# A change to a kernel

A Trainium2 kernel in raw Bass. Each change is traced through the code before it is run; then its result is given, and at the end why.

## The inputs

From the reference program:

~~~python
kernel_name = 'mk_gnn_resnorm_d4_gnn_r32_8f9b25'
~~~

The reference program's inputs, by name, type and shape:

~~~text
x: float32 [50000, 128]
src: int32 [25000]
dst: int32 [25000]
edge_attr_16: float32 [25000, 16]
L0_gnn_W_neigh: float32 [256, 128]
L0_gnn_b_neigh: float32 [128]
L1_gnn_W1: float32 [128, 128]
L1_gnn_W2: float32 [128, 128]
L2_gnn_Wl: float32 [512, 128]
L2_gnn_bl: float32 [512]
L2_gnn_Wr: float32 [512, 128]
L2_gnn_br: float32 [512]
L2_gnn_We: float32 [512, 16]
L2_gnn_att: float32 [4, 128]
L2_gnn_conv_bias: float32 [128]
L2_gnn_g1: float32 [128]
L2_gnn_beta1: float32 [128]
L2_gnn_W1: float32 [256, 128]
L2_gnn_b1: float32 [256]
L2_gnn_W2: float32 [128, 256]
L2_gnn_b2: float32 [128]
L2_gnn_g2: float32 [128]
L2_gnn_beta2: float32 [128]
L3_gnn_W1: float32 [128, 128]
L3_gnn_att_src1: float32 [2, 64]
L3_gnn_att_dst1: float32 [2, 64]
L3_gnn_b1: float32 [128]
L3_gnn_Wsk1: float32 [128, 128]
L3_gnn_bsk1: float32 [128]
L3_gnn_W2: float32 [128, 128]
L3_gnn_att_src2: float32 [2, 64]
L3_gnn_att_dst2: float32 [2, 64]
L3_gnn_b2: float32 [128]
L3_gnn_Wsk2: float32 [128, 128]
L3_gnn_bsk2: float32 [128]
~~~

## The kernel

This version passes the check below. Parts that the changes do not touch are left out, as marked.

~~~python
from contextlib import ExitStack
import numpy as np
import concourse.bass as bass
from concourse import mybir
F32, I32, F16, BF16, U16 = mybir.dt.float32, mybir.dt.int32, mybir.dt.float16, mybir.dt.bfloat16, mybir.dt.uint16
ALU, ACT, AX = mybir.AluOpType, mybir.ActivationFunctionType, mybir.AxisListType
P = 128
D = 128
NODES, EDGES = 50000, 25000
GB = 4
BLOCK = P * GB
SLOT = 4
NB = SLOT * -(-NODES // (SLOT * BLOCK))
NPAD = NB * BLOCK
GC, SLOTS = 7, 4
TURN = GC * SLOTS
J = TURN * -(-EDGES // (P * TURN))
EPAD = P * J
TURNS = J // TURN
ROW = D + 4
HEADS, HD = 4, 4 * D
ATT_IN = 16
WD = 2 + ATT_IN
WS = 2
LOW = 256
HIGH = NPAD // LOW
BIG = 1.0e30
GCN_BETA = (float(np.log(np.float32(1.5))), float(np.log(np.float32(1.25))))
# ... lines 29 to 40 stand in the diff
assert NPAD % LOW == 0 and HIGH <= LOW and J % TURN == 0
assert NPAD % TILE == 0 and TILES % TILE_TURN == 0 and EPAD % TILE == 0 and EQ <= P and J == 2 * EQ and STEPS <= 512
class Phase:
    def __init__(self, nc, name, freed=""):
        self.nc, self.name, self.stack, self.sems = nc, name, ExitStack(), []
# ... lines 46 to 50 left out
    def sb(self, name, shape, dt=F32):
        return self.stack.enter_context(self.nc.sbuf_tensor(f"{self.name}_{name}", shape, dt))
    def ps(self, name, shape, dt=F32):
        return self.stack.enter_context(self.nc.psum_tensor(f"{self.name}_{name}", shape, dt))
# ... lines 55 to 67 left out
def slot_sems(ph, name, slots=SLOT):
    sems = Slots(ph.sem(f"{name}{s}") for s in range(slots))
    if name in ph.freed_names:
        sems.base = 1
        ph.freed.append(sems)
    return sems
def done(engine, sems, turn, s, per_turn=1):
    engine.wait_ge(sems[s], (turn + 1) * per_turn + sems.base)
def free(engine, sems, turn, s, per_turn=1):
    assert sems.base == 1
    engine.wait_ge(sems[s], turn * per_turn + 1)
def bank_free(engine, sems, turn, s, per_turn=1, banks=1):
# ... lines 80 to 89 left out
def constants(nc, keep, stack):
    def sb(name, shape, dt=F32):
        return stack.enter_context(nc.sbuf_tensor(name, shape, dt))
    keep.ident, keep.ones = sb("ident", [P, P]), sb("ones", [P, P])
    keep.ident_h, keep.ones_h = sb("ident_h", [P, P], F16), sb("ones_h", [P, P], F16)
    keep.tri_h, keep.iota_h = sb("tri_h", [P, P], F16), sb("iota_h", [P, LOW], F16)
    keep.ones_b, keep.ident_b = sb("ones_b", [P, P], BF16), sb("ident_b", [P, P], BF16)
    keep.eps, keep.minus_half, keep.minus_one = (sb(n, [P, GB]) for n in ("eps", "minus_half", "minus_one"))
    keep.node_of, keep.from_one, keep.chunk_no = sb("node_of", [P, TILE]), sb("from_one", [P, STEPS]), sb("chunk_no", [P, 2])
    with Phase(nc, "const") as ph:
        node_i, from_one_i, chunk_i = ph.sb("node_i", [P, TILE], I32), ph.sb("from_one_i", [P, STEPS], I32), ph.sb("chunk_i", [P, 2], I32)
        iota_i, filled, iota_done = ph.sb("iota_i", [P, LOW], I32), ph.sem("filled"), ph.sem("iota_done")
        shaped = ph.sem("shaped")
        with nc.Block() as block:
            @block.gpsimd
            def _(pool):
                pool.memset(keep.ident[:, :], 0.0).then_inc(filled, 1)
                pool.memset(keep.ones[:, :], 1.0).then_inc(filled, 1)
                pool.memset(keep.ones_h[:, :], 1.0).then_inc(filled, 1)
                pool.iota(iota_i[:, :], [[1, LOW]], base=0, channel_multiplier=0).then_inc(iota_done, 1)
                pool.iota(node_i[:, :], [[1, 2], [2, P]], base=0, channel_multiplier=0).then_inc(iota_done, 1)
                pool.iota(from_one_i[:, :], [[1, STEPS]], base=1, channel_multiplier=0).then_inc(iota_done, 1)
# ... lines 112 to 131 left out
def sort_pass(nc, keep, name, words, digits, high, load, target):
    with Phase(nc, name, freed="written") as ph:
# ... lines 134 to 159 left out
        scattered, written = slot_sems(ph, "scattered", SLOTS), slot_sems(ph, "written", SLOTS)
# ... lines 161 to 260 left out
def load_edges(nc, src, dst, attr):
    def load(block, ph, pay, loaded):
        ends = ph.sb("ends", [P, 2, J], I32)
        ends_in = ph.sem("ends_in")
        n = 16 if attr is not None else 0
        @block.sync
        def _(sp):
            keys = (dst, src) if attr is not None else (src, dst)
            for i, a in enumerate(keys):
                sp.dma_start(ends[:, i, :], a.rearrange("(p j) -> p j", p=P)).then_inc(ends_in, 16)
            if attr is not None:
                sp.dma_start(pay[:, :, 2:2 + ATT_IN], attr.rearrange("(p j) a -> p j a", p=P)).then_inc(loaded, 16)
        @block.gpsimd
        def _(pool):
            pool.wait_ge(ends_in, 32)
            pool.tensor_copy(pay[:, :, 0], ends[:, 0, :]).then_inc(loaded, 1)
            pool.tensor_copy(pay[:, :, 1], ends[:, 1, :]).then_inc(loaded, 1)
        return n + 2
    return load
def load_sorted(rows):
    def load(block, ph, pay, loaded):
        @block.sync
        def _(sp):
            sp.dma_start(pay[:, :, :], rows.rearrange("(p j) w -> p j w", p=P)).then_inc(loaded, 16)
        return 16
    return load
# ... lines 287 to 295 left out
def edge_tables(nc, keep, name, rows, words, stack, full):
    e = Edges()
    def sb(n, shape, dt=F32):
        return stack.enter_context(nc.sbuf_tensor(f"{name}_{n}", shape, dt))
# ... lines 300 to 315 left out
    with Phase(nc, name + "t") as ph:
        pay, key = ph.sb("pay", [P, J, words]), ph.sb("key", [P, J])
        after, before = ph.sb("after", [P, 1]), ph.sb("before", [P, 1])
# ... lines 319 to 326 left out
        with nc.Block() as block, nc.allow_non_contiguous_dma(reason="one word of an edge's payload"):
# ... lines 328 to 385 left out
            def _(pe):
                pe.wait_ge(diag_ready, 2)
                pe.matmul(spread[:, :, :], keep.ones[:, :], diag[:, :, :], start=True, stop=True).then_inc(spread_done, 1)
# ... lines 389 to 427 left out
class Places:
# ... lines 429 to 434 left out
    def wait(self, place):
        self.engine.wait_ge(self.sem, self.first + place)
def edge_sum(nc, keep, name, e, agg, prepare, table=None, fetched=0):
    out_width = agg.shape[1]
    with Phase(nc, name, freed="written") as ph:
# ... lines 440 to 445 left out
        gathered = slot_sems(ph, "gathered", SLOTS)
        scattered, written = slot_sems(ph, "scattered", SLOTS), slot_sems(ph, "written", SLOTS)
        step, summed = ph.sem("step"), ph.sem("summed")
        carried, fix_in, fix_done, fix_out = ph.sem("carried"), ph.sem("fix_in"), ph.sem("fix_done"), ph.sem("fix_out")
        with nc.Block() as block:
# ... lines 451 to 509 left out
            def _(dve):
# ... lines 511 to 514 left out
                with dve.Fori(0, TURNS) as turn:
                    count = Places(dve, step, turn * per_turn)
                    for s in range(SLOTS):
# ... lines 518 to 521 left out
                        def add_before(k, ready):
                            before = msg[:, s, k - 1, 0:D] if k else msg[:, (s - 1) % SLOTS, GC - 1, 0:D]
                            count.wait(max(ready, add_before.last))
# ... lines 525 to 529 left out
                        count.wait(count.n)
# ... lines 531 to 540 left out
def walk_tables(nc, keep, name, rows, words, stack):
    e = Edges()
    def sb(n, shape, dt=F32):
        return stack.enter_context(nc.sbuf_tensor(f"{name}_{n}", shape, dt))
    e.other_i, e.krel = sb("other_i", [P, J], I32), sb("krel", [P, STEPS])
    e.table, e.close = sb("table", [1, BATCHES, WORDS], U16), sb("close", [1, TILES], U16)
    with Phase(nc, name + "w") as ph:
# ... lines 548 to 551 left out
        begun, opened = ph.sb("begun", [EQ, 2, STEPS], BF16), ph.sb("opened", [EQ, 2, TILES], BF16)
        chosen, tile_off = ph.sb("chosen", [EQ, 2, STEPS], BF16), ph.sb("tile_off", [P, STEPS])
        chunk_i, tile_i = ph.sb("chunk_i", [1, BATCHES, STEPB], I32), ph.sb("tile_i", [1, BATCHES, STEPB], I32)
        bank_i, four_i = ph.sb("bank_i", [1, BATCHES, STEPB], I32), ph.sb("four_i", [1, BATCHES, STEPB], I32)
        begun_ps, opened_ps = ph.ps("begun_ps", [P, 512]), ph.ps("opened_ps", [P, 512])
        high_ps, low_ps, other_ps = ph.ps("high_ps", [P, 512]), ph.ps("low_ps", [P, 512]), ph.ps("other_ps", [P, 2, TILE])
        loaded, chain, marked, counted = ph.sem("loaded"), ph.sem("chain"), ph.sem("marked"), ph.sem("counted")
        picked, keyed, turned = ph.sem("picked"), ph.sem("keyed"), ph.sem("turned")
        with nc.Block() as block:
# ... lines 561 to 568 left out
            def _(dve):
# ... lines 570 to 572 left out
                link(dve.tensor_scalar(high_i[:, :], key_i[:, :], LOW.bit_length() - 1, None, ALU.logical_shift_right))
# ... lines 574 to 577 left out
                for h in range(2):
                    dve.tensor_scalar(begun[:, h, :], keep.from_one[0:EQ, :], starts[:, h:h + 1], None, ALU.is_ge)\
                        .then_inc(marked, 1)
                for h in range(2):
                    dve.tensor_scalar(opened[:, h, :], keep.from_one[0:EQ, 0:TILES], seen[:, h:h + 1], None, ALU.is_ge)\
                        .then_inc(marked, 1)
                link(dve.tensor_scalar(low_i[:, :], key_i[:, :], LOW - 1, None, ALU.bitwise_and))
                dve.tensor_copy(high[:, :], high_i[:, :]).then_inc(marked, 1)
                dve.tensor_copy(low[:, :], low_i[:, :]).then_inc(marked, 1)
                dve.wait_ge(counted, 1)
                for h in range(2):
                    dve.tensor_scalar(chosen[:, h, :], begun_ps[0:EQ, 0:STEPS], keep.chunk_no[0:EQ, h:h + 1], None, ALU.is_equal)\
                        .then_inc(picked, 1)
                link(dve.tensor_tensor(tile_off[:, :], begun_ps[:, 0:STEPS], keep.from_one[:, :], ALU.subtract))
                flat = [a[:, :, :].rearrange("o b k -> o (b k)") for a in (chunk_i, tile_i)]
                link(dve.tensor_scalar(flat[0], begun_ps[0:1, 0:STEPS], -1.0, None, ALU.add))
                link(dve.tensor_scalar(flat[1], tile_off[0:1, :], -1.0, None, ALU.mult))
# ... lines 595 to 603 stand in the diff
                link(dve.tensor_tensor(tile_off[:, :], tile_off[:, :], high_ps[:, 0:STEPS], ALU.add))
                link(dve.scalar_tensor_tensor(e.krel[:, :], tile_off[:, :], float(TILE), low_ps[:, 0:STEPS], ALU.mult, ALU.add))
            @block.tensor
            def _(pe):
# ... lines 608 to 612 left out
                for h in range(2):
                    pe.matmul(begun_ps[:, 0:STEPS], keep.ones_b[0:EQ, :], begun[:, h, :], start=h == 0, stop=h == 1)
                for h in range(2):
                    ins = pe.matmul(opened_ps[:, 0:TILES], keep.ones_b[0:EQ, :], opened[:, h, :], start=h == 0, stop=h == 1)
                ins.then_inc(counted, 1)
                pe.wait_ge(picked, 2)
                for of, to in ((high, high_ps), (low, low_ps)):
                    for h in range(2):
                        ins = pe.matmul(to[:, 0:STEPS], of[:, h * P:(h + 1) * P], chosen[:, h, :], start=h == 0, stop=h == 1)
# ... lines 622 to 625 left out
def walk(nc, keep, name, e, rows, table, summed, out, start):
    width, fetched = out.shape[1], table.shape[1]
    with Phase(nc, name) as ph:
        hot = ph.sb("hot", [P, HOTS, STEPB, TILE])
        ev = ph.sb("ev", [P, EV, 2, width])
        bank = ph.ps("bank", [P, RING * 512])
        got = [ph.sem(f"got{n}") for n in range(7)]
        ready, hot_ready, steps_done = ph.sem("ready"), ph.sem("hot_ready"), ph.sem("steps_done")
        begun, taken, cleared = ph.sem("begun"), ph.sem("taken"), ph.sem("cleared")
        stored = [ph.sem(f"stored{k}") for k in range(EV)]
        start.memory(ph)
        with nc.Block() as block:
            @block.gpsimd
            def _(pool):
                def landed(g):
                    pool.wait_ge(got[g % 7], 64 * (g // 7 + 1))
                    pool.sem_inc(ready, 1)
                for g in range(J // 4):
                    for c in range(4 * g, 4 * g + 4):
                        pool.indirect_dma_start(out=rows[:, c, 0:fetched], out_offset=None, in_=table,
# ... lines 646 to 652 left out
            def _(dve):
                start.prepare(dve, rows)
                with dve.Fori(0, BATCHES // HOTS) as turn:
                    for s in range(HOTS):
                        dve.wait_ge(steps_done, turn * (HOTS * STEPB) + (s + 1) * STEPB)
                        for k in range(STEPB):
                            ins = dve.tensor_scalar(hot[:, s, k, :], keep.node_of[:, :],
                                                    e.krel[:, bass.ds(turn * (HOTS * STEPB) + s * STEPB + k, 1)], None, ALU.is_equal)
                        ins.then_inc(hot_ready, 1)
            @block.tensor
            def _(pe):
                for k in range(RING):
# ... lines 665 to 667 left out
                flat = e.table[:, :, :].rearrange("o b w -> o (b w)")
                with pe.Fori(0, BATCHES // HOTS) as turn:
                    for s in range(HOTS):
                        why = "walk_tables counts steps, chunks and tiles"
                        _, word = nc.values_load_multi_w_load_instructions(
# ... lines 673 to 682 stand in the diff
                                ins = pe.matmul(bank[:, bass.ds(to * 512 + h * width, summed)], hot[:, s, k, h * P:(h + 1) * P],
                                                rows[:, bass.ds(chunk, 1), 0:summed], start=False, stop=False, skip_group_check=True)
                            ins.then_inc(steps_done, 1)
            @block.scalar
            def _(act):
                def tile_bank(k):
                    return bank[:, k % RING * 512:k % RING * 512 + 2 * width].rearrange("p (h d) -> p h d", h=2)
                for k in range(EV):
                    act.sem_inc(stored[k], 16)
                act.sem_inc(taken, 1)
                act.wait_ge(cleared, 1)
                for k in range(RING - 1):
                    start.begin(act, 0, k, tile_bank(k), False).then_inc(begun, 1)
                act.sem_inc(steps_done, HOTS * STEPB)
                def tiles(turn, last):
                    for k in range(TILE_TURN):
                        if k % 4 == 0:
                            _, v = nc.values_load_multi_w_load_instructions(
                                e.close[0:1, bass.ds(turn * TILE_TURN + k, 4)], engines=[mybir.EngineType.Activation], min_val=0,
                                max_val=STEPS + HOTS * STEPB, skip_runtime_bounds_check_because="walk_tables counts steps")
                        act.wait_ge(stored[k % EV], turn * (16 * TILE_TURN // EV) + 16 * (k // EV + 1))
# ... lines 704 to 706 left out
                        start.begin(act, turn, k + RING - 1, tile_bank(k + RING - 1), last).then_inc(begun, 1)
                with act.Fori(0, TILES // TILE_TURN - 1) as turn:
                    tiles(turn, False)
                tiles(TILES // TILE_TURN - 1, True)
            @block.sync
            def _(sp):
                for k in range(FED):
                    start.load(sp, 0, k)
                def tiles(turn, last):
                    for k in range(TILE_TURN):
                        sp.wait_ge(taken, turn * TILE_TURN + k + 2)
                        sp.dma_start(tile_rows(out, turn, k), ev[:, k % EV, :, :]).then_inc(stored[k % EV], 16)
# ... lines 719 to 723 left out
                for k in range(EV):
                    sp.wait_ge(stored[k], 16 * (TILES // EV + 1))
# ... lines 726 to 769 left out
class PrepareAttention:
# ... lines 771 to 775 left out
    def __call__(self, dve, turn, s, msg, count, add_before):
        cols = bass.ds(turn * TURN + s * GC, GC)
        ready = count(dve.tensor_tensor(
# ... lines 779 to 784 left out
class PrepareGatv2:
    steps = (HEADS - 1) * GC
    def __init__(self, keep, xt, wl, bl_parts, alpha):
        self.keep, self.xt, self.wl, self.bl_parts, self.alpha = keep, xt, wl, bl_parts, alpha
    def start(self, block, ph, msg, cleared, written):
# ... lines 790 to 815 left out
        def _(pe):
            def product(turn, c):
# ... lines 818 to 825 left out
    def __call__(self, dve, turn, s, msg, count, add_before):
        ready = [0] * GC
        def head(k, h):
            c = s * GC + k
            part, weight = self.xl_ps[k][:, h * D:(h + 1) * D], self.alpha[:, h, bass.ds(turn * TURN + c, 1)]
            if h == 1:
                dve.wait_ge(self.first_head, turn * TURN + c + 1)
            else:
                count.wait(ready[k])
            ready[k] = count(dve.scalar_tensor_tensor(msg[:, s, k, 0:D], part, weight, msg[:, s, k, 0:D],
                                                      ALU.mult, ALU.add))
        for k in range(0, GC, 2):
# ... lines 838 to 843 left out
            count.wait(ready[pair[-1]])
# ... lines 845 to 852 left out
class Steps:
    def __init__(self, engine, sem, turn, per_turn):
        self.engine, self.sem, self.first, self.per_turn, self.n = engine, sem, turn * per_turn, per_turn, 0
    def __call__(self, ins):
        ins.then_inc(self.sem, 1)
        self.n += 1
    def wait(self):
        self.engine.wait_ge(self.sem, self.first + self.n)
# ... lines 861 to 863 left out
def norm_sums(dve, aside, r, stats, mv, done):
# ... lines 865 to 867 left out
    aside.wait()
# ... lines 869 to 874 left out
def norm_scale(pool, keep, st, mv, rstd, done):
    st(pool.tensor_tensor(rstd, mv[:, :, 1], keep.eps[:, :], ALU.add))
    st.wait()
    pool.tensor_tensor(rstd, rstd, keep.minus_half[:, :], ALU.pow).then_inc(done, 1)
def norm_shift(pool, keep, st, mv, rstd, shift, done):
    st(pool.tensor_tensor(rstd, mv[:, :, 1], keep.eps[:, :], ALU.add))
    st.wait()
    st(pool.tensor_tensor(rstd, rstd, keep.minus_half[:, :], ALU.pow))
    st.wait()
    st(pool.tensor_tensor(shift, mv[:, :, 0], rstd, ALU.mult))
    st.wait()
# ... lines 886 to 898 left out
def pipeline(engine, *stages, per_turn=SLOT, total=NB):
    first = max(lag for lag, _ in stages) // per_turn + 1
    def steps(turn, peeled):
        for s in range(per_turn):
            for lag, fn in stages:
                if not peeled or 0 <= turn * per_turn + s - lag < total:
                    fn(turn + (s - lag) // per_turn, (s - lag) % per_turn)
    for turn in range(first):
        steps(turn, True)
    with engine.Fori(first, total // per_turn) as turn:
        steps(turn, False)
    for turn in range(total // per_turn, total // per_turn + first):
        steps(turn, True)
def node_sage(nc, keep, x, agg, w, bias, y1):
    with Phase(nc, "n0", freed="turned added stored y_ready x1_ready sums_ready meaned inverted") as ph:
        wa, wb, b, b_rest = ph.sb("wa", [P, D]), ph.sb("wb", [P, D]), ph.sb("b", [1, D]), ph.sb("b_rest", [1, D])
        bias_part, bias_parts = [ph.sb(f"bias_part{i}", [1, D], BF16) for i in range(3)], ph.sb("bias_parts", [3, GB, D], BF16)
# ... lines 916 to 922 stand in the diff
        stats, mv, rstd = ph.sb("stats", [P, SLOT, GB, 6]), ph.sb("mv", [P, SLOT, GB, 2]), ph.sb("rstd", [P, SLOT, GB])
        xt_ps = [ph.ps(f"xt_ps{q}", [P, GB, P]) for q in range(BANKS)]
        at_ps = [ph.ps(f"at_ps{q}", [P, GB, P]) for q in range(BANKS)]
        y_ps = [ph.ps(f"y_ps{s}", [P, GB, D]) for s in range(SLOT)]
        w_ready = ph.sem("w_ready")
        chain, parts_split, parts_in = ph.sem("chain"), ph.sem("parts_split"), ph.sem("parts_in")
        weights, added = ph.sem("weights"), slot_sems(ph, "added")
        x_in, ag_in = slot_sems(ph, "x_in"), slot_sems(ph, "ag_in")
        stored = slot_sems(ph, "stored")
        turned, moved, y_ready, x1_ready, steps = (
            slot_sems(ph, "turned"), slot_sems(ph, "moved"), slot_sems(ph, "y_ready"), slot_sems(ph, "x1_ready"), ph.sem("steps"))
        sums_ready, rstd_ready, cleared, norm_step = (
            slot_sems(ph, "sums_ready"), slot_sems(ph, "rstd_ready"), ph.sem("cleared"), ph.sem("norm_step"))
        with nc.Block() as block:
# ... lines 937 to 948 left out
                        sp.wait_ge(turned[s], used)
                        sp.dma_start(xs[:, s], block_rows(x, turn, s)).then_inc(x_in[s], 16)
                        sp.dma_start(ag[:, s], block_rows(agg, turn, s)).then_inc(ag_in[s], 16)
            @block.gpsimd
# ... lines 953 to 959 stand in the diff
                    free(pool, added, turn, s)
                    pool.tensor_tensor(q[:, s, 0, :], ag[:, s, :, D], keep.ones[:, 0:GB], ALU.add).then_inc(counted[s], 1)
# ... lines 962 to 971 stand in the diff
                    st(pool.tensor_tensor(rstd[:, s, :], mv[:, s, :, 1], keep.minus_half[:, :], ALU.pow))
                    st.wait()
# ... lines 974 to 980 stand in the diff
                pe.wait_ge(parts_in, 16 * 3 * GB)
                def turn_over(turn, s):
                    done(pe, x_in, turn, s, 16)
                    done(pe, meaned, turn, s)
# ... lines 985 to 990 left out
                def product(turn, s):
                    done(pe, moved, turn, s, 2)
                    free(pe, x1_ready, turn, s)
                    pe.matmul(y_ps[s][:, :, :], keep.ones_b[0:3, :], bias_parts[:, :, :], start=True, stop=False, skip_group_check=True)
                    for g in range(GB):
                        pe.matmul(y_ps[s][:, g, :], xt[:, s, g, :], wa[:, :], start=False, stop=False, skip_group_check=True)
# ... lines 997 to 1003 stand in the diff
                act.wait_ge(cleared, 2)
                def apply(turn, s):
                    done(act, rstd_ready, turn, s)
                    free(act, stored, turn, s, 16)
                    done(act, meaned, turn, s)
                    act.activation(o[:, s, :, D], rq[:, s, 0, :], ACT.Copy).then_inc(inverted[s], 1)
                    norm_act(act, y_ps[s], rstd[:, s], shift[:, s], o[:, s]).then_inc(x1_ready[s], 1)
                def store(turn, s):
                    done(act, x1_ready, turn, s)
                    done(act, added, turn, s)
                    act.dma_start(block_rows(y1, turn, s), o[:, s]).then_inc(stored[s], 16)
                def move(turn, s):
                    done(act, turned, turn, s)
# ... lines 1017 to 1023 stand in the diff
            def _(dve):
                dve.memset(ninths[:, :], 2.0 / 9.0).then_inc(cleared, 1)
                dve.memset(o[:, :, :, :], 0.0).then_inc(cleared, 1)
                dve.wait_ge(cleared, 2)
# ... lines 1028 to 1033 left out
                def sums(turn, s):
                    st = Steps(dve, steps, turn * SLOT + s, NORM_STEPS + GB)
# ... lines 1036 to 1039 left out
                    st.wait()
# ... lines 1041 to 1044 left out
                    st.wait()
                    dve.scalar_tensor_tensor(mv[:, s, :, 1], mv[:, s, :, 1], LN_EPS, q[:, s, 0, :], ALU.add, ALU.mult).then_inc(sums_ready[s], 1)
                def mean(turn, s):
                    st = Steps(dve, mean_steps, turn * SLOT + s, 2)
                    done(dve, ag_in, turn, s, 16)
                    st(dve.tensor_scalar(q[:, s, 1, :], ag[:, s, :, D], 1.0, None, ALU.max))
                    st.wait()
                    done(dve, counted, turn, s)
                    free(dve, inverted, turn, s)
                    st(dve.reciprocal(rq[:, s], q[:, s]))
# ... lines 1055 to 1061 stand in the diff
        near = ph.sb("near", [P, D])
        ys, ag = ph.sb("ys", [P, SLOT, GB, ROW]), ph.sb("ag", [P, SLOT, GB, D])
        t, xp, xt = ph.sb("t", [P, SLOT, GB, D]), ph.sb("xp", [P, SLOT, GB, D]), ph.sb("xt", [P, SLOT, GB, P])
        o, r = ph.sb("o", [P, SLOT, GB, D]), ph.sb("r", [P, SLOT, GB, D])
# ... lines 1066 to 1070 left out
        y_in, ag_in, stored = slot_sems(ph, "y_in"), slot_sems(ph, "ag_in"), slot_sems(ph, "stored")
        own_ready, xp_ready, turned, moved, y_ready, out_ready = (
            slot_sems(ph, n) for n in ("own_ready", "xp_ready", "turned", "moved", "y_ready", "out_ready"))
        sums_ready, rstd_ready, pool_step, steps = slot_sems(ph, "sums_ready"), slot_sems(ph, "rstd_ready"), ph.sem("pool_step"), ph.sem("steps")
        with nc.Block() as block:
# ... lines 1076 to 1087 left out
            def _(pool):
                def deviation(turn, s):
                    st = Steps(pool, pool_step, turn * SLOT + s, 2)
                    done(pool, sums_ready, turn, s)
                    st(pool.tensor_tensor(rstd[:, s, :], mv[:, s, :, 1], keep.minus_half[:, :], ALU.pow))
                    st.wait()
                    st(pool.tensor_tensor(shift[:, s, :], mv[:, s, :, 0], rstd[:, s, :], ALU.mult))
                    st.wait()
                    pool.tensor_tensor(shift[:, s, :], shift[:, s, :], keep.minus_one[:, :], ALU.mult).then_inc(rstd_ready[s], 1)
                pipeline(pool, (4, deviation))
            @block.tensor
            def _(pe):
# ... lines 1100 to 1104 left out
                def turn_over(turn, s):
# ... lines 1106 to 1110 left out
                def product(turn, s):
# ... lines 1112 to 1118 left out
            def _(act):
# ... lines 1120 to 1124 left out
                def apply(turn, s):
# ... lines 1126 to 1128 left out
                def move(turn, s):
# ... lines 1130 to 1132 left out
                def store(turn, s):
                    done(act, out_ready, turn, s)
                    act.dma_start(block_rows(x2, turn, s), o[:, s]).then_inc(stored[s], 16)
# ... lines 1136 to 1139 left out
            def _(dve):
# ... lines 1141 to 1159 left out
                def sums(turn, s):
# ... lines 1161 to 1164 left out
                    st.wait()
# ... lines 1166 to 1168 left out
                    st.wait()
# ... lines 1170 to 1173 left out
                    st.wait()
# ... lines 1175 to 1183 left out
ATT_PARTS = ((0, 0), (0, 1), (0, 2), (1, 0), (1, 1), (2, 0))
PARTS_IN = len(ATT_PARTS) * ATT_IN + 3
def gatv2_weights(nc, keep, stack, w):
    g = Keep()
    def sb(name, shape, dt=F32):
        return stack.enter_context(nc.sbuf_tensor(f"gat2_{name}", shape, dt))
    g.wl, g.wr, g.att = sb("wl", [P, HD]), sb("wr", [P, HD]), sb("att", [P, HD])
    g.edge, g.bl_parts = sb("edge", [PARTS_IN, HD], BF16), sb("bl_parts", [3, HD], BF16)
    with Phase(nc, "g2w") as ph:
        both = ph.sb("both", [1, 3, HD])
        part, bias_part = ([ph.sb(f"{n}{i}", [1, HD], BF16) for i in range(3)] for n in ("part", "bias_part"))
# ... lines 1195 to 1198 left out
        with nc.Block() as block:
            @block.sync
            def _(sp):
# ... lines 1202 to 1210 left out
                for i in range(3):
                    row = len(ATT_PARTS) * ATT_IN + i
                    sp.dma_start(g.edge[row:row + 1, :], bias_part[i][0:1, :]).then_inc(spread, 16)
                    sp.dma_start(g.bl_parts[i:i + 1, :], part[i][0:1, :]).then_inc(spread, 16)
# ... lines 1215 to 1226 left out
def gatv2_logits(nc, keep, e, g, x, xt, logits):
    with Phase(nc, "lg", freed="turned") as ph:
# ... lines 1229 to 1237 left out
        sums = ph.sb("sums", [P, 2, HEADS, GC])
# ... lines 1239 to 1241 left out
        gathered = slot_sems(ph, "gathered", SLOTS)
        turned = slot_sems(ph, "turned", SLOTS)
# ... lines 1244 to 1246 left out
        with nc.Block() as block:
# ... lines 1248 to 1265 left out
            def _(pe):
                def turn_over(turn, c):
# ... lines 1268 to 1276 left out
                def product(turn, c):
# ... lines 1278 to 1286 left out
            def _(act):
                ph.free_slots(act)
                def move(turn, c):
# ... lines 1290 to 1300 left out
            def _(dve):
                ones = len(ATT_PARTS) * ATT_IN
                dve.memset(parts[:, :, :, ones:PARTS_IN], 1.0).then_inc(parts_ready, 1)
                def split(turn, c):
# ... lines 1305 to 1310 left out
                    def part(first, count):
                        return parts[:, q, :, first * ATT_IN:(first + count) * ATT_IN].rearrange("p k (n a) -> p k n a", n=count)
                    st(dve.tensor_copy(part(0, 3), att.unsqueeze(2).broadcast_to([P, GC, 3, ATT_IN])))
                    st.wait()
                    st(dve.tensor_tensor(rest[:, q], att, parts[:, q, :, 0:ATT_IN], ALU.subtract))
                    st.wait()
                    st(dve.tensor_copy(part(3, 2), rest[:, q].unsqueeze(2).broadcast_to([P, GC, 2, ATT_IN])))
                    st.wait()
                    st(dve.tensor_tensor(rest[:, q], rest[:, q], parts[:, q, :, 3 * ATT_IN:4 * ATT_IN], ALU.subtract))
                    st.wait()
                    dve.tensor_copy(parts[:, q, :, 5 * ATT_IN:6 * ATT_IN], rest[:, q]).then_inc(parts_ready, 1)
                def move(turn, c):
# ... lines 1323 to 1329 left out
                def score(turn, c):
# ... lines 1331 to 1334 left out
                    for h in range(HEADS):
                        part = slice(h * D, (h + 1) * D)
# ... lines 1337 to 1339 left out
                    if k == GC - 1:
                        dve.wait_ge(scored, turn * TURN + c + 1)
                        dve.tensor_copy(logits[:, :, bass.ds(turn * TURN + s * GC, GC)], sums[:, s % 2]).then_inc(grouped, 1)
                pipeline(dve, (0, split), (4, move), (5, leaky), (6, score), per_turn=TURN, total=J)
SLOPE = 0.2
def softmax(nc, keep, e, heads, logits, out, name, make_logits=None, top=None, total=None):
    with Phase(nc, name) as ph:
        mem = reduce_memory(ph, heads)
        red = ph.sb("red", [P, heads, J])
        chain, ready, done = ph.sem("chain"), ph.sem("ready"), ph.sem("done")
        top = top if top is not None else red[:, :, :]
        with nc.Block() as block:
            @block.vector
            def _(dve):
# ... lines 1354 to 1358 left out
                dve.sem_inc(ready, 1)
                dve.wait_ge(done, 1)
                sums = total if total is not None else red[:, :, :]
# ... lines 1362 to 1367 left out
            def _(act):
                act.wait_ge(ready, 1)
# ... lines 1370 to 1374 left out
def gatv2_edges(nc, keep, e, w, x, agg):
    with ExitStack() as stack:
# ... lines 1377 to 1379 left out
        alpha = stack.enter_context(nc.sbuf_tensor("alpha", [P, HEADS, J], F32))
# ... lines 1381 to 1383 left out
def gat_edges(nc, keep, name, e, h, agg):
    with ExitStack() as stack:
        def sb(n, shape):
            return stack.enter_context(nc.sbuf_tensor(f"{name}_{n}", shape, F32))
# ... lines 1388 to 1391 left out
        with Phase(nc, name + "g", freed="kept") as ph:
# ... lines 1393 to 1395 left out
            gathered, kept = slot_sems(ph, "gathered", SLOTS), slot_sems(ph, "kept", SLOTS)
# ... lines 1397 to 1443 left out
def node_gatv2(nc, keep, x2, agg, w, gat, x3, h3):
    with Phase(nc, "n2", freed="f_ready h_out h_ready y_ready turned3 x3_out turned1 x3_ready scaled2 sums1") as ph:
# ... lines 1446 to 1462 left out
        x_in, ag_in, x3_out, h_out = (slot_sems(ph, n) for n in ("x_in", "ag_in", "x3_out", "h_out"))
        x_added = slot_sems(ph, "x_added")
        scaled2a = ph.sem("scaled2a")
        added, sums1, rstd1, normed1, scaled1 = (slot_sems(ph, n) for n in ("added", "sums1", "rstd1", "normed1", "scaled1"))
        turned1, moved1, f_ready, gelued, y_ready = (slot_sems(ph, n) for n in ("turned1", "moved1", "f_ready", "gelued", "y_ready"))
        sums2, rstd2, scaled2 = (slot_sems(ph, n) for n in ("sums2", "rstd2", "scaled2"))
        sums3, rstd3, x3_ready = (slot_sems(ph, n) for n in ("sums3", "rstd3", "x3_ready"))
        turned3, moved3, h_ready, h_kept = (slot_sems(ph, n) for n in ("turned3", "moved3", "h_ready", "h_kept"))
# ... lines 1471 to 1473 left out
        with nc.Block() as block, nc.allow_non_contiguous_dma(reason="the FFN's first bias, a column for each half"):
# ... lines 1475 to 1498 left out
            def _(pool):
                pool.wait_ge(w_ready, 1)
                def add(turn, s):
                    done(pool, x_in, turn, s, 16)
                    free(pool, turned1, turn, s)
                    pool.tensor_tensor(r1[:, s], xs[:, s], wide(vec["conv_bias"][:, :]), ALU.add).then_inc(added[s], 1)
# ... lines 1505 to 1507 left out
                def deviation(i, sums, out):
# ... lines 1509 to 1520 left out
            def _(dve):
# ... lines 1522 to 1533 left out
                def wait(sem, turn, s):
                    dve.wait_ge(sem, turn * SLOT + s + 1)
# ... lines 1536 to 1543 left out
                def statistics(i, r):
                    def fn(turn, s):
                        if i == 2:
                            done(dve, scaled2, turn, s)
                        else:
                            wait(summed[i], turn, s)
# ... lines 1550 to 1553 left out
                def together(i, out):
                    def fn(turn, s):
                        wait(taken[i], turn, s)
# ... lines 1557 to 1571 left out
                def second_residual(turn, s):
                    done(dve, rstd2, turn, s)
                    done(dve, x_added, turn, s)
                    wait(scaled2a, turn, s)
# ... lines 1576 to 1664 left out
class Attend:
    FIRST_STEPS, LAST_STEPS = 6, 3
    def __init__(self, ph, hs, ag):
# ... lines 1668 to 1674 left out
        self.h_in, self.ag_in = slot_sems(ph, "h_in"), slot_sems(ph, "ag_in")
        self.less_ready, self.exps_ready, self.share_ready = (slot_sems(ph, n) for n in ("less_ready", "exps_ready", "share_ready"))
        self.u_ready = slot_sems(ph, "u_ready")
# ... lines 1678 to 1681 left out
    def first(self, dve, turn, s):
        a, h = self, GAT_HEADS
        st = Steps(dve, a.steps[0], turn * SLOT + s, a.FIRST_STEPS)
# ... lines 1685 to 1689 left out
        st.wait()
        st(dve.scalar_tensor_tensor(a.own[:, s], a.own[:, s], SLOPE, a.own[:, s], ALU.mult, ALU.max))
        st(dve.tensor_tensor(a.top[:, s], a.top[:, s], a.ag[:, s, :, D:D + h], ALU.add))
        st.wait()
        st(dve.tensor_tensor(a.most[:, s], a.top[:, s], a.own[:, s], ALU.max))
        st.wait()
# ... lines 1696 to 1701 left out
    def last(self, dve, turn, s):
        a = self
        st = Steps(dve, a.steps[1], turn * SLOT + s, a.LAST_STEPS)
        done(dve, a.exps_ready, turn, s)
        st(dve.tensor_tensor(a.total[:, s], a.ag[:, s, :, D + GAT_HEADS:ROW], a.exps[:, s, 0], ALU.mult))
        st.wait()
        st(dve.scalar_tensor_tensor(a.total[:, s], a.total[:, s], 1e-16, a.exps[:, s, 1], ALU.add, ALU.add))
        st.wait()
        free(dve, a.u_ready, turn, s)
        st(dve.reciprocal(a.total[:, s], a.total[:, s]))
        st.wait()
# ... lines 1713 to 1721 left out
def node_gat(nc, keep, x3, h3, agg, one, two, s2, h2):
    with Phase(nc, "n3", freed="h_out product_ready r_ready share_ready exps_ready u_ready s_out turned added") as ph:
# ... lines 1724 to 1732 left out
        x_in, added, turned, moved, r_ready, relued = (slot_sems(ph, n) for n in ("x_in", "added", "turned", "moved", "r_ready", "relued"))
        weighed = slot_sems(ph, "weighed")
        product_ready, s_ready, h_kept, s_out, h_out = (slot_sems(ph, n) for n in ("product_ready", "s_ready", "h_kept", "s_out", "h_out"))
        n_weights = 16 * 9
        with nc.Block() as block, nc.allow_non_contiguous_dma(reason="two biases, a float on each partition"):
            @block.sync
            def _(sp):
# ... lines 1740 to 1746 left out
                with sp.Fori(0, NTURN) as turn:
                    used = sp.snap(turn + 1)
                    for s in range(SLOT):
                        sp.wait_ge(turned[s], used)
                        sp.wait_ge(added[s], used)
# ... lines 1752 to 1754 left out
            def _(pool):
                pool.wait_ge(w_ready, 1)
                def add(turn, s):
                    done(pool, x_in, turn, s, 16)
                    free(pool, s_out, turn, s, 16)
                    pool.tensor_tensor(xb[:, s], xs[:, s], wide(bias2[:, :]), ALU.add).then_inc(added[s], 1)
# ... lines 1761 to 1783 left out
            def _(pe):
                pe.wait_ge(w_ready, 1)
                def turn_over(turn, s):
# ... lines 1787 to 1800 left out
                def product(turn, s):
# ... lines 1802 to 1811 left out
            def _(act):
                ph.free_slots(act)
                act.wait_ge(w_ready, 1)
                def store(turn, s):
                    done(act, s_ready, turn, s)
                    act.dma_start(block_rows(s2, turn, s), xb[:, s]).then_inc(s_out[s], 16)
# ... lines 1818 to 1824 left out
                def move(turn, s):
# ... lines 1826 to 1836 left out
def node_last(nc, keep, s2, h2, agg, out):
    with Phase(nc, "n4", freed="weighed stored share_ready exps_ready u_ready out_ready sums_ready") as ph:
# ... lines 1839 to 1842 left out
        s_in, sums_ready, rstd_ready, out_ready, stored = (slot_sems(ph, n) for n in ("s_in", "sums_ready", "rstd_ready", "out_ready", "stored"))
        shift, own_steps, weighed = ph.sb("shift", [P, SLOT, GB]), ph.sem("own_steps"), slot_sems(ph, "weighed")
        dve_steps, pool_steps = ph.sem("dve_steps"), ph.sem("pool_steps")
        with nc.Block() as block:
            @block.sync
            def _(sp):
                with sp.Fori(0, NTURN) as turn:
                    used = sp.snap(turn + 1)
                    for s in range(SLOT):
                        sp.wait_ge(weighed[s], used)
                        a.load(sp, turn, s, used, h2, agg)
                        sp.dma_start(ss[:, s], block_rows(s2, turn, s)).then_inc(s_in[s], 16)
            @block.gpsimd
            def _(pool):
                def deviation(turn, s):
# ... lines 1858 to 1860 left out
                def own(turn, s):
# ... lines 1862 to 1864 left out
                    st.wait()
# ... lines 1866 to 1869 left out
            def _(dve):
                def sums(turn, s):
# ... lines 1872 to 1876 left out
                    st.wait()
# ... lines 1878 to 1884 left out
            def _(act):
                ph.free_slots(act)
                def store(turn, s):
                    done(act, out_ready, turn, s)
                    act.dma_start(block_rows(out, turn, s), os[:, s]).then_inc(stored[s], 16)
                def apply(turn, s):
# ... lines 1891 to 1896 left out
def find_descents(nc, keep, dst, descents):
    with Phase(nc, "fd") as ph:
# ... lines 1899 to 1901 left out
        loaded, chain, counted, summed, preset = (ph.sem(n) for n in ("loaded", "chain", "counted", "summed", "preset"))
        view = dst.rearrange("(p j) -> p j", p=P)
        with nc.Block() as block, nc.allow_non_contiguous_dma(reason="the first edge of each partition"):
# ... lines 1905 to 1910 left out
            def _(dve):
# ... lines 1912 to 1916 left out
                dve.tensor_reduce(count[:, :], flags[:, :], AX.X, ALU.add).then_inc(counted, 1)
# ... lines 1918 to 1920 left out
            def _(pe):
                pe.wait_ge(counted, 1)
                pe.matmul(total_ps[:, :], keep.ones[:, :], count[:, :], start=True, stop=True).then_inc(summed, 1)
def lay_out_sorted(nc, src, dst, attr, target):
    with Phase(nc, "lo") as ph:
        pay = ph.sb("pay", [P, J, WD])
        loaded, stored = ph.sem("loaded"), ph.sem("stored")
        with nc.Block() as block:
            n_loads = load_edges(nc, src, dst, attr)(block, ph, pay, loaded)
            @block.scalar
            def _(act):
                act.wait_ge(loaded, n_loads)
                act.dma_start(target.rearrange("(p j) w -> p j w", p=P), pay[:, :, :]).then_inc(stored, 16)
                act.wait_ge(stored, 16)
# ... lines 1935 to 1941 stand in the diff
    with ExitStack() as stack:
        keep = Keep()
        constants(nc, keep, stack)
        descents = stack.enter_context(nc.sbuf_tensor("descents", [P, 1], I32))
        find_descents(nc, keep, dst, descents)
        unsorted = nc.values_load(descents[0:1, 0:1], min_val=0, max_val=EPAD)
        with nc.If(unsorted > 0):
            sort_pass(nc, keep, "d1", WD, LOW, False, load_edges(nc, src, dst, attr), by_dst[0])
# ... lines 1950 to 1960 stand in the diff
            with nc.sbuf_tensor("y_rows", [P, J, ROW], F32) as rows:
                walk(nc, keep, "e1a", on_src, rows, y1, D, m1, FromRows(y1))
                walk(nc, keep, "e1b", on_src, rows, m1, D, z2, FromScaledRows(m1))
            node_gcn(nc, keep, y1, z2, (gcn["W1"], gcn["W2"]), GCN_BETA, x2)
        to_dst = edge_tables(nc, keep, "e", by_dst[1], WD, stack, True)
# ... lines 1966 to 1971 left out
def kernel(**inputs):
# ... lines 1973 to 1987 left out
    src, dst = (take(n, padded(inputs[n], EPAD, NPAD - 1)) for n in ("src", "dst"))
    attr = take("edge_attr_16", padded(inputs["edge_attr_16"], EPAD, 0))
# ... lines 1990 to 1996 left out
    gnn(nc, x, src, dst, attr, {"W": sage["W_neigh"], "b": sage["b_neigh"]}, gcn, gat2, gat, out)
    r = run_bass_kernel_spmd(nc, [arrays], core_ids=[0])
    return r.results[0]["out"][:NODES]
~~~

## The check

Each version is built for the chip and then run in the instruction-level simulator with its race detector on. The run must end, and the outputs must be finite and agree with the reference within bounds. A version can fail by a data race, a semaphore race, a deadlock, NaN or inf, wrong values, a read of memory that it has not written, or a refusal by the build. The simulator fills memory that was never written with NaN and refuses most reads of bytes that still belong to an earlier tile. The race detector takes semaphore waits and drains, with what follows from them, as order. Queue order serves between TensorE's matmuls and transposes, except in the row-tile case below; on another engine it does not order a compute instruction's write after an earlier compute instruction's read, whatever the distance. It also counts as data races, when nothing orders them, two engines on one PSUM bank and 32-partition quadrant, reads included; two matmuls from different row tiles of one tiling mode into one bank and quadrant; and two Pool instructions in which different Q7 cores both read or both write the same 16 partitions, the cores being counted from each operand's start partition. A wait on an engine's compute instruction covers its earlier compute instructions. Most reads of SBUF or PSUM bytes last written under another tensor's name are refused, padding included.

## Change 1, to the kernel above

~~~diff
--- before.py
+++ after.py
@@ -29,12 +29,11 @@
 FAR = 65536.0
 TILE = 2 * P
 TILES = NPAD // TILE
-STEPB = 11
-HALF = 6
-WORDS = STEPB + 4
-STEPS = -(-(TILES + J - 1) // (2 * STEPB)) * 2 * STEPB
+RING, HOTS = 8, 3
+STEPB = 6
+WORDS = STEPB + 2
+STEPS = -(-(TILES + J - 1) // (HOTS * STEPB)) * HOTS * STEPB
 BATCHES = STEPS // STEPB
-RING, HOTS = 8, 2
 EQ = EPAD // TILE
 EV, FED = 4, 10
 TILE_TURN = 40
@@ -595,9 +594,8 @@
                 link(dve.tensor_scalar(bank_i[:, :, :], tile_i[:, :, :], RING - 1, 8, ALU.bitwise_and, ALU.logical_shift_left))
                 link(dve.tensor_scalar(four_i[:, :, :], chunk_i[:, :, :], 2, None, ALU.logical_shift_right))
                 dve.tensor_tensor(e.table[:, :, 0:STEPB], chunk_i[:, :, :], bank_i[:, :, :], ALU.add)
-                for n, k in enumerate((HALF - 1, STEPB - 1)):
-                    dve.tensor_scalar(e.table[:, :, STEPB + 2 * n], four_i[:, :, k], 1.0, None, ALU.add)
-                    dve.tensor_scalar(e.table[:, :, STEPB + 2 * n + 1], tile_i[:, :, k], 1.0, None, ALU.add)
+                dve.tensor_scalar(e.table[:, :, STEPB], four_i[:, :, STEPB - 1], 1.0, None, ALU.add)
+                dve.tensor_scalar(e.table[:, :, STEPB + 1], tile_i[:, :, STEPB - 1], 1.0, None, ALU.add)
                 dve.scalar_tensor_tensor(e.close[:, :], opened_ps[0:1, 0:TILES], float(HOTS * STEPB - 1),
                                          keep.from_one[0:1, 0:TILES], ALU.add, ALU.add)
                 dve.wait_ge(keyed, 1)
@@ -673,10 +671,9 @@
                             flat[0:1, bass.ds(turn * (HOTS * WORDS) + s * WORDS, WORDS)], engines=[mybir.EngineType.PE],
                             min_val=0, max_val=RING << 8, skip_runtime_bounds_check_because=why)
                         pe.wait_ge(hot_ready, turn * HOTS + s + 1)
+                        pe.wait_ge(ready, word[STEPB])
+                        pe.wait_ge(begun, word[STEPB + 1])
                         for k in range(STEPB):
-                            if k % HALF == 0:
-                                pe.wait_ge(ready, word[STEPB + k // HALF * 2])
-                                pe.wait_ge(begun, word[STEPB + k // HALF * 2 + 1])
                             chunk = nc.s_assert_within(word[k] & 255, 0, J - 1, skip_runtime_bounds_check_because=why)
                             to = nc.s_assert_within(word[k] >> 8, 0, RING - 1, skip_runtime_bounds_check_because=why)
                             for h in range(2):
@@ -916,7 +913,7 @@
         xs, ag = ph.sb("xs", [P, SLOT, GB, D]), ph.sb("ag", [P, SLOT, GB, ROW])
         shift, q, part = ph.sb("shift", [P, SLOT, GB]), ph.sb("q", [P, SLOT, 2, GB]), ph.sb("part", [P, SLOT, GB])
         rq, ninths = ph.sb("rq", [P, SLOT, 2, GB]), ph.sb("ninths", [P, GB])
-        counted, meaned, inverted = slot_sems(ph, "counted"), slot_sems(ph, "meaned"), slot_sems(ph, "inverted")
+        counted, mixed, meaned, inverted = (slot_sems(ph, n) for n in ("counted", "mixed", "meaned", "inverted"))
         mean_steps, pool_step = ph.sem("mean_steps"), ph.sem("pool_step")
         o = ph.sb("o", [P, SLOT, GB, ROW])
         xt, at = ph.sb("xt", [P, SLOT, GB, P]), ph.sb("at", [P, SLOT, GB, P])
@@ -953,7 +950,7 @@
             def _(pool):
                 pool.wait_ge(cleared, 2)
                 def degree(turn, s):
-                    st = Steps(pool, pool_step, turn * SLOT + s, 2)
+                    st = Steps(pool, pool_step, turn * SLOT + s, 1)
                     done(pool, ag_in, turn, s, 16)
                     free(pool, sums_ready, turn, s)
                     free(pool, meaned, turn, s)
@@ -962,10 +959,7 @@
                     done(pool, counted, turn, s)
                     st(pool.tensor_tensor(part[:, s, :], q[:, s, 0, :], ninths[:, :], ALU.mult))
                     st.wait()
-                    st(pool.tensor_tensor(part[:, s, :], part[:, s, :], keep.ones[:, 0:GB], ALU.add))
-                    st.wait()
-                    free(pool, stored, turn, s, 16)
-                    pool.tensor_tensor(o[:, s, :, D + 1], part[:, s, :], q[:, s, 0, :], ALU.mult).then_inc(added[s], 1)
+                    pool.tensor_tensor(part[:, s, :], part[:, s, :], keep.ones[:, 0:GB], ALU.add).then_inc(mixed[s], 1)
                 def deviation(turn, s):
                     st = Steps(pool, norm_step, turn * SLOT + s, 2)
                     done(pool, sums_ready, turn, s)
@@ -974,7 +968,11 @@
                     st(pool.tensor_tensor(shift[:, s, :], mv[:, s, :, 0], rstd[:, s, :], ALU.mult))
                     st.wait()
                     pool.tensor_tensor(shift[:, s, :], shift[:, s, :], keep.minus_one[:, :], ALU.mult).then_inc(rstd_ready[s], 1)
-                pipeline(pool, (0, degree), (3, deviation))
+                def factor(turn, s):
+                    done(pool, mixed, turn, s)
+                    free(pool, stored, turn, s, 16)
+                    pool.tensor_tensor(o[:, s, :, D + 1], part[:, s, :], q[:, s, 0, :], ALU.mult).then_inc(added[s], 1)
+                pipeline(pool, (3, deviation), (3, factor), (0, degree))
             @block.tensor
             def _(pe):
                 pe.wait_ge(w_ready, 1)
@@ -997,7 +995,7 @@
                         ins = pe.matmul(y_ps[s][:, g, :], at[:, s, g, :], wb[:, :], start=False, stop=g == GB - 1,
                                         skip_group_check=True)
                     ins.then_inc(y_ready[s], 1)
-                pipeline(pe, (2, product), (0, turn_over))
+                pipeline(pe, (2, product), (1, turn_over))
             @block.scalar
             def _(act):
                 ph.free_slots(act)
@@ -1017,7 +1015,7 @@
                     free(act, y_ready, turn, s)
                     act.activation(xt[:, s], xt_ps[s % BANKS][:, :, :], ACT.Copy).then_inc(moved[s], 1)
                     act.activation(at[:, s], at_ps[s % BANKS][:, :, :], ACT.Copy).then_inc(moved[s], 1)
-                pipeline(act, (3, apply), (0, move), (3, store))
+                pipeline(act, (4, apply), (1, move), (4, store))
                 for s in range(SLOT):
                     done(act, stored, NTURN - 1, s, 16)
             @block.vector
@@ -1055,7 +1053,7 @@
                     st.wait()
                     dve.tensor_tensor(ag[:, s, :, 0:D], ag[:, s, :, 0:D], rq[:, s, 1, :].unsqueeze(2).broadcast_to([P, GB, D]),
                                       ALU.mult).then_inc(meaned[s], 1)
-                pipeline(dve, (2, sums), (0, mean))
+                pipeline(dve, (0, mean), (3, sums))
 def node_gcn(nc, keep, y1, agg, w, beta, x2):
     with Phase(nc, "n1", freed="xp_ready turned y_ready sums_ready stored out_ready") as ph:
         w1, w2, wm, mix_t = ph.sb("w1", [P, D]), ph.sb("w2", [P, D]), ph.sb("wm", [P, D]), ph.sb("mix_t", [P, D])
@@ -1935,7 +1933,7 @@
 def gnn(nc, x, src, dst, attr, sage, gcn, gat2, gat, out):
     def dram(name, shape):
         return nc.dram_tensor(name, shape, F32, kind="Internal").ap()
-    by_dst, by_src = [dram(f"by_dst{i}", (EPAD, WD)) for i in range(2)], [dram(f"by_src{i}", (EPAD, WS)) for i in range(2)]
+    by_dst, by_src = [dram(f"by_dst{i}", (EPAD, WD)) for i in range(2)], dram("by_src", (EPAD, WS))
     agg_dst, m1 = dram("agg_dst", (NPAD, ROW)), dram("m1", (NPAD, ROW))
     y1, h3, h4 = (dram(n, (NPAD, ROW)) for n in ("y1", "h3", "h4"))
     z2, x2, x3, s4 = (dram(n, (NPAD, D)) for n in ("z2", "x2", "x3", "s4"))
@@ -1950,11 +1948,10 @@
             sort_pass(nc, keep, "d2", WD, HIGH, True, load_sorted(by_dst[0]), by_dst[1])
         with nc.Else():
             lay_out_sorted(nc, src, dst, attr, by_dst[1])
-        sort_pass(nc, keep, "s1", WS, LOW, False, load_edges(nc, src, dst, None), by_src[0])
-        sort_pass(nc, keep, "s2", WS, HIGH, True, load_sorted(by_src[0]), by_src[1])
+        sort_pass(nc, keep, "s2", WS, HIGH, True, load_edges(nc, src, dst, None), by_src)
         with ExitStack() as walk_stack:
             on_dst = walk_tables(nc, keep, "d", by_dst[1], WD, walk_stack)
-            on_src = walk_tables(nc, keep, "s", by_src[1], WS, walk_stack)
+            on_src = walk_tables(nc, keep, "s", by_src, WS, walk_stack)
             with nc.sbuf_tensor("x_rows", [P, J, ROW], F32) as rows:
                 walk(nc, keep, "e0", on_dst, rows, x, ROW, agg_dst, FromZero(ROW))
             node_sage(nc, keep, x, agg_dst, sage["W"], sage["b"], y1)
~~~

### Trace

1. The diff in order.
 - Constants: `STEPB` 11 to 6, `HOTS` 2 to 3, `WORDS` 15 to 8, `HALF` removed; shapes of `hot`, `table`, `chunk_i`, `tile_i`, `bank_i`, `four_i`.
 - `walk_tables`: one pair of wait words per batch, columns `STEPB` and `STEPB + 1`.
 - `walk` on TensorE: the waits on `ready` and `begun` move before the `k` loop.
 - `node_sage`: new semaphores `mixed`.
 - Pool `degree`: one counted step instead of two; it ends with `part` and `mixed[s]`. The last multiply into `o[:, s, :, D + 1]` moves to `factor`.
 - Pool stages: `(3, deviation), (3, factor), (0, degree)`.
 - TensorE: `turn_over` lag 0 to 1.
 - ScalarE: `apply`, `store` lag 3 to 4, `move` 0 to 1.
 - VectorE: `(0, mean), (3, sums)` in place of `(2, sums), (0, mean)`.
 - `gnn`: `by_src` becomes one tensor; pass `s1` removed, `s2` loads raw edges.

2. Constants. NB = 4·25 = 100, NPAD = 51200, TILES = 200, J = 28·7 = 196. TILES + J − 1 = 395. Old: 18·22 = 396. New: ceil(395/18) = 22, so 22·18 = 396. STEPS stays at 396, BATCHES = 66, and 66/3 = 22 turns exactly. `hot` is 18 KiB per partition against 22 KiB before, so space shrinks.

3. Table words. `e.table[:, :, 0:STEPB]` writes words 0 to 5, and the two new `tensor_scalar` lines write 6 and 7, each over `[1, 66]`. All 8 words of each batch are written under the name `table`. TensorE reads `bass.ds(turn * (HOTS * WORDS) + s * WORDS, WORDS)`: turn 0 slot 0 starts at 0, turn 21 slot 2 starts at 504 + 16 = 520 and ends at 528 = 66·8. In bounds.

4. Can the coarser wait on `begun` hang? A batch has 6 steps. If its first step is on tile t, its last is at most on t + 5, so the wait asks for t + 6 begun tiles. ScalarE begins 7 at the start and tile k + 7 after taking tile k, so tile t + 5 needs tile t − 2 taken. Tile t − 2 closed before this batch began, so its steps are already issued. The old first half also spanned 6 steps. No cycle here.

5. `hot` slots. VectorE waits `turn * 18 + (s + 1) * 6` on `steps_done`, which ScalarE raises by 18 first. Batch 0 needs 6, batch 2 needs 18: both met. Batch 3 needs 24, which is 18 plus the six steps of batch 0, the former user of slot 0. Last batch 65 needs 396, which is 18 plus the 378 steps of batches 0 to 62. The count closes the reuse.

6. Dropping `s1`. Is the order by the low digit needed by the source walk? The walk compares `node_of` with `krel`, built as `(high - tile) * TILE + low`, and TILE = 256 equals LOW, so a tile is exactly one high digit. Within a tile, any order gives the same one-hot sums apart from rounding order. `load_edges(..., None)` writes both words of `pay` and returns 2, as the earlier `s1` call had. How `sort_pass` forms the high digit is left out; the printed lines show no dependence on the low pass.

7. `part` and `q` under the split. `factor` waits `done(pool, mixed, turn, s)`; `mixed` is not in the freed list, so its base is 0 and block 0 needs 1, given by the second write of `part`. The next `degree` in that slot waits `free(pool, added, turn, s)`, which is `added[s] >= turn + 1`, reached only after the previous turn's `factor` read `part` and `q`. At iteration i, `factor(i − 3)` precedes `degree(i)`, so `factor(i − 4)` has been issued. Data order holds. One counted step per block agrees with `Steps(..., 1)`.

8. Stage order on the queues. `pipeline` runs the stages in the order given, for each `s`. VectorE now runs, at iteration i, `mean(i)` then `sums(i − 3)`. Pool runs `deviation(i − 3)`, `factor(i − 3)`, `degree(i)`. Is there a wait each way?
 - `mean` has `done(dve, counted, turn, s)`; `counted[s]` is raised by `degree`, by `pool.tensor_tensor(q[:, s, 0, :], ...).then_inc(counted[s], 1)`.
 - `deviation` has `done(pool, sums_ready, turn, s)`; `sums_ready[s]` is raised by the last instruction of `sums`.

9. By hand, turn 0 peeled. s = 0, 1, 2: the lag-3 stages are skipped, since −3, −2, −1 are below 0. Pool issues `degree(0)`, `degree(1)`, `degree(2)`, each needing only its loads and the initial frees, so `counted[0..2]` become 1. VectorE issues `mean(0)`, `mean(1)`, `mean(2)`, which proceed.
 s = 3: 0·4 + 3 − 3 = 0 is allowed. Pool first runs `deviation(0)`: `sums_ready` is in the freed list, base 1, so it waits `sums_ready[0] >= 2`, with 1 present. VectorE first runs `mean(3)`: it waits `counted[3] >= 1`, with 0 present. `counted[3]` comes from `degree(3)`, behind `deviation(0)` on Pool. The second `sums_ready[0]` comes from `sums(0)`, behind `mean(3)` on VectorE.

10. Could anything else break this circle? The only printed increments are those quoted and the initial free, which the base already counts. A wait holds the instructions behind it: the Trainium skill describes the VectorE and Pool queues as strict FIFO. In the old order `sums(1)` preceded `mean(3)`, with `sums(0)` an iteration earlier, and `degree(3)` preceded `deviation(0)`. Both orders are now turned round.

11. The other lags. ScalarE with lag 4 gives `first` = 2, so turns 0 and 1 are peeled, the loop is 2 to 24 and the tail 25 and 26; every block is covered. TensorE at lag 1 puts `product(i − 2)` before `turn_over(i − 1)`, and ScalarE's `move(i − 1)` follows that. Neither feeds `counted[3]`.

12. Weighing. The walk, the table and the single sort pass trace clean. In `node_sage`, Pool and VectorE block each other at the fourth block on every schedule, each holding the instruction the other needs. The forecast is a hang in that phase.

Verdict before the run: it deadlocks (chance of passing: 3 in 100).

### Result

The version deadlocked.

~~~text
DeadlockException: Deadlock detected!
simulate(): machine quiescent with 8 timeline(s) still parked — deadlock:
  Core 0: DVE waits for PL, PL waits for DVE.
  The program has branches, so an instruction said to be still to come may never run.
  Core 0: DVE is stuck at I-6231 (EventSemaphore, just before kernel.py:1052): n0_counted3 (Sem103) is 0 and must be >= 1. PL I-5565 (TensorTensor, kernel.py:958) would add 1, but comes 7 instructions after I-5553, where PL is stuck; 1 more instruction would add to it.
  Core 0: PL is stuck at I-5553 (TensorTensor, kernel.py:966): n0_sums_ready0 (Sem156) is 1 and must be >= 2. DVE I-6247 (TensorScalarPtr, kernel.py:1044) would add 1, but comes 12 instructions after I-6231, where DVE is stuck; 1 more instruction would add to it.
  Core 0: SP is stuck at I-23776 (FusedRegOps, just before kernel.py:947): n0_turned3 (Sem142) is 1 and must be >= 2. PE I-5823 (Matmult, kernel.py:987) would add 1, but comes 8 instructions after I-5815, where PE is stuck; 1 more instruction would add to it.
  Core 0: PE is stuck at I-5815 (EventSemaphore, just before kernel.py:985): n0_meaned3 (Sem111) is 1 and must be >= 2. DVE I-6234 (TensorTensor, kernel.py:1054) would add 1, but comes 2 instructions after I-6231, where DVE is stuck; 1 more instruction would add to it.
  Core 0: ACT is stuck at I-5980 (EventSemaphore, just before kernel.py:1007): n0_rstd_ready0 (Sem160) is 0 and must be >= 1. PL I-5557 (TensorTensor, kernel.py:970) would
~~~

## Trying a fix

Step 9 found it: DVE parks in `mean` of block 3 on n0_counted3 at 0, PL in `deviation` of block 0 on n0_sums_ready0 at 1. Turning round either queue breaks the circle; Pool's is chosen, because it keeps `mean` ahead of `sums`.

~~~diff
--- before.py
+++ after.py
@@ -973,5 +973,5 @@
                     free(pool, stored, turn, s, 16)
                     pool.tensor_tensor(o[:, s, :, D + 1], part[:, s, :], q[:, s, 0, :], ALU.mult).then_inc(added[s], 1)
-                pipeline(pool, (3, deviation), (3, factor), (0, degree))
+                pipeline(pool, (0, degree), (3, deviation), (3, factor))
             @block.tensor
             def _(pe):
~~~

`degree(i)` now needs only results of block i - 4, among them `added` from `factor(i - 4)`, already issued one iteration earlier. So `counted` frees `mean(i)`, then `sums(i - 3)` runs and frees `deviation(i - 3)`. ScalarE's `apply(i - 4)`, which frees `rq`, comes late enough too. No count or space changes. What remains is a fault behind the hang, in left-out waits, or in values after the single source sort; that seems unlikely. Chance of passing: 87 in 100.

The patched version passed the check.

The run confirms that the changed Pool line breaks the circle, for the check; the patched version was not run on a chip. The patch cures the fault and gives up only the change's Pool stage order. `pipeline(dve, (3, sums), (0, mean))` is the other place to mend, not run. "Needs only results of block i - 4" is false: `degree` also has `done(pool, ag_in, turn, s, 16)`, the load of its own block.

## Why change 1 failed

The deciding rule is that a wait holds back everything behind it on its own engine. The circle comes from the stage order in the two `pipeline` calls, and the rule rests on the Trainium skill's PSUM page, by which the VectorE and GpSimd queues are strict FIFO. Before the change, Pool issued `degree` ahead of `deviation` and VectorE issued the lagged `sums` ahead of `mean`. A chip would hang too, since neither semaphore could ever reach the value waited for (not run).

The trace in hindsight. The trace's forecast of a hang was right. Step 9 decided it, and step 10 gave the queue order that makes the circle final. Recounted: 395 steps padded to 396, 66 batches, 22 turns, table end at 528, 378 steps before batch 63. The patched version differs from the failing one only in the Pool stage order, so it keeps the new walk tables, the coarser `begun` wait and the single `sort_pass`; its pass settles those doubts for the simulator. Step 6 on the removed `s1` rested partly on left-out lines of `sort_pass`, and said so.

To carry over. When a change reorders software-pipeline stages on two in-order engines that wait on each other in both directions, write out both queues from the first iteration where the lagged stage runs, and check that the two engines do not each hold, behind an unmet wait, the increment that the other's wait needs.
